# A change to a kernel

A Trainium2 kernel in raw Bass. Each change is traced through the code before it is run; then its result is given, and at the end why.

## The inputs

From the reference program:

~~~python
kernel_name = 'mk_seq_postln_d1_jaxref_r4_eec7fc'
_drawn_inputs = setup_inputs
def setup_inputs(seed: int=0):
    np.random.seed(seed)
    _w = jnp.asarray
    def _L0_attn_setup():
        import jax, jax.numpy as jnp
        import numpy as np
        B, T, C = (2, 512, 256)
        N_HEAD = 16
        HEAD_DIM = C // N_HEAD
        ATTN_MODE = 'local'
        LOCAL_ATTN_CTX = 64
        def build_mask(n, attn_mode, local_attn_ctx):
            i = jnp.arange(n)[:, None]
            j = jnp.arange(n)[None, :]
            causal = j <= i
            if attn_mode == 'all':
                return causal
            if attn_mode == 'local':
                return causal & (j >= i - local_attn_ctx)
            if attn_mode == 'strided':
                return causal & (j % local_attn_ctx == 0)
            raise ValueError(attn_mode)
        key = jax.random.key(seed)
        k1, k2, k3 = jax.random.split(key, 3)
        s = 0.02
        return {'x': jax.random.normal(k1, (B, T, C), dtype=jnp.float32), 'W_attn': jax.random.normal(k2, (C, 3 * C), dtype=jnp.float32) * s, 'b_attn': jnp.zeros((3 * C,), dtype=jnp.float32), 'W_proj': jax.random.normal(k3, (C, C), dtype=jnp.float32) * s, 'b_proj': jnp.zeros((C,), dtype=jnp.float32)}
    _L0_attn_in = _L0_attn_setup()
    def _L0_ffn_setup():
        import jax, jax.numpy as jnp
        import numpy as np
        LN_EPS = 1e-12
        key = jax.random.key(seed)
        ks = jax.random.split(key, 8)
        B, S, H, I, E = (4, 512, 256, 1024, 8)
        sH = 1.0 / np.sqrt(H)
        sI = 1.0 / np.sqrt(I)
        return {'hidden_states': jax.random.normal(ks[0], (B, S, H), dtype=jnp.float32), 'Wr': jax.random.uniform(ks[1], (E, H), jnp.float32, -sH, sH), 'W1': jax.random.uniform(ks[2], (E, H, I), jnp.float32, -sH, sH), 'b1': jax.random.uniform(ks[3], (E, I), jnp.float32, -sH, sH), 'Wo': jax.random.uniform(ks[4], (I, H), jnp.float32, -sI, sI), 'bo': jax.random.uniform(ks[5], (H,), jnp.float32, -sI, sI), 'gamma': jnp.ones((H,), jnp.float32), 'beta': jnp.zeros((H,), jnp.float32)}
    _L0_ffn_in = _L0_ffn_setup()
    _d = {'L0_attn_x': _L0_attn_in['x'], 'L0_attn_W_attn': _L0_attn_in['W_attn'], 'L0_attn_b_attn': _L0_attn_in['b_attn'], 'L0_attn_W_proj': _L0_attn_in['W_proj'], 'L0_attn_b_proj': _L0_attn_in['b_proj'], 'L0_ffn_Wr': _L0_ffn_in['Wr'], 'L0_ffn_W1': _L0_ffn_in['W1'], 'L0_ffn_b1': _L0_ffn_in['b1'], 'L0_ffn_Wo': _L0_ffn_in['Wo'], 'L0_ffn_bo': _L0_ffn_in['bo'], 'L0_ffn_gamma': _L0_ffn_in['gamma'], 'L0_ffn_beta': _L0_ffn_in['beta']}
    _x0 = _d['L0_attn_x']
    _d['L0_attn_x'] = jax.random.normal(jax.random.fold_in(jax.random.key(seed), 1), (2, 2048, 256), dtype=_x0.dtype)
    del _x0
    return _d
def setup_inputs(seed=0):
    import zlib
    import numpy as np
    out = dict(_drawn_inputs(seed))
    spreads = {'L0_attn_b_attn': (0.0, 0.1),
     'L0_attn_b_proj': (0.0, 0.1),
     'L0_ffn_gamma': (1.0, 0.2),
     'L0_ffn_beta': (0.0, 0.1)}
    factors = {'L0_attn_W_attn': 3.177, 'L0_ffn_b1': 8.0, 'L0_ffn_bo': 5.907}
    for name, (base, spread) in spreads.items():
        noise = np.random.default_rng([zlib.crc32(name.encode()), seed]).standard_normal(out[name].shape)
        drawn = base * np.exp(spread * noise) if base else spread * noise
        out[name] = jnp.asarray(drawn.astype(out[name].dtype))
    for name, factor in factors.items():
        out[name] = (out[name] * factor).astype(out[name].dtype)
    return out
~~~

## The kernel

This version passes the check below. Parts that the changes do not touch are left out, as marked.

~~~python
import concourse.bass as bass
from concourse import mybir
from contextlib import ExitStack
def attention_then_routed_ffn(
    nc: bass.Bass,
    x: bass.AP,
    w_attn: bass.AP,
    b_attn: bass.AP,
    w_proj: bass.AP,
    b_proj: bass.AP,
    w_router: bass.AP,
    w1: bass.AP,
# ... lines 13 to 18 left out
):
# ... lines 20 to 23 left out
    AX = mybir.AxisListType
    P = 128
    B, T, C = x.shape
    E, _, I = w1.shape
# ... lines 28 to 32 left out
    TILES = N // P
    SEQ = T // P
    CC = C // P
# ... lines 36 to 41 left out
    LEAD = 4
# ... lines 43 to 53 left out
    W_UP = 64.0
    W_DOWN = 1.0 / W_UP
# ... lines 56 to 61 left out
    UNITS = E * CC
# ... lines 63 to 69 left out
    def wait(eng, sem, count):
        if not isinstance(count, int) or count > 0:
            eng.wait_ge(sem, count)
    ctx = ExitStack()
    with ctx:
        def sb(name, shape, dt):
            return ctx.enter_context(nc.sbuf_tensor(name, shape, dt))
        def sem(name):
            return ctx.enter_context(nc.semaphore(name))
# ... lines 79 to 81 left out
        wp = [sb(f"wp_{s}", [P, CC, C + E], f16) for s in ("hi", "lo")]
# ... lines 83 to 85 left out
        wp_in = w1s[1][:, UNITS - 5, :].bitcast(f32).rearrange("p (k c) -> p k c", c=C)
        wpT = w1s[1][:, UNITS - 6, :].bitcast(f32).rearrange("p (c r) -> p c r", c=CC)
        bvT, bpT = (w1s[1][:, UNITS - 7, n * 2 * C:(n + 1) * 2 * C].bitcast(f32).rearrange("p (k t) -> p k t", k=CC)
# ... lines 89 to 93 left out
        bp = sb("bp", [P, C], f32)
# ... lines 95 to 97 left out
        wr_in = sb("wr_in", [E, C], f32)
        wr_mean = sb("wr_mean", [E, 1], f32)
        lb = sb("lb", [P, E], f32)
        wrT = sb("wrT", [P, CC, E], f32)
# ... lines 102 to 108 left out
        before = sb("before", [P, P], bf16)
# ... lines 110 to 144 left out
        lx = sb("lx", [P, 4, E], f32)
# ... lines 146 to 211 left out
        ps = ctx.enter_context(nc.psum_tensor("ps", [P, 8, 512], f32))
        def ps_x(t):
            return ps[:, 0 if t >= LEAD else 4 + t % 2, 0:CC * P].rearrange("p (k t) -> p k t", k=CC)
        def ps_qk(t):
            return ps[:, 6 if t < LEAD and t % 2 else 0, :].rearrange("p (w m t) -> p w m t", w=2, m=CC)
        ps_proj = ps[:, 1, 0:C + E]
        ps_v = ps[:, 1, 0:C + E]
        ps_s = [ps[:, k, :] for k in (2, 5, 2, 3)]
        ps_t = [ps[:, k, :] for k in (4, 5, 3, 4)]
        ps_num = ps[:, 6, 0:UNITS_T * BLK].rearrange("p (u q) -> p u q", u=UNITS_T)
        ps_den = ps[:, 6, 448:448 + BLK]
# ... lines 223 to 232 stand in the diff
        ps_sx = [ps[:, 6 + k, 0:CC * P].rearrange("p (k t) -> p k t", k=CC) for k in range(2)]
        qk_w_ld, v_w_ld, attn_w_ld = sem("qk_w_ld"), sem("v_w_ld"), sem("attn_w_ld")
        small_ld, ffn_w_ld = sem("small_ld"), sem("ffn_w_ld")
        xin_ld = [sem(f"xin_ld{k}") for k in range(3)]
        rows_st = [sem(f"rows_st{k}") for k in range(2)]
        qk_st = [sem(f"qk_st{k}") for k in range(2)]
# ... lines 239 to 244 left out
        consts_done, consts_step, masks_done, zeros_done, less_step = sem("consts_done"), sem("consts_step"), sem("masks_done"), sem("zeros_done"), sem("less_step")
# ... lines 246 to 248 left out
        whi_done, wlo_done, bqkl_done = sem("whi_done"), sem("wlo_done"), sem("bqkl_done")
        centre_step, turned_out, bias_done, lb_done = sem("centre_step"), sem("turned_out"), sem("bias_done"), sem("lb_done")
        setupT_done, setupT_out = sem("setupT_done"), sem("setupT_out")
        xT_done, xh_done, xl_done = sem("xT_done"), sem("xh_done"), sem("xl_done")
        qk_done, qkh_done, qkl_done = sem("qk_done"), sem("qkh_done"), sem("qkl_done")
        v_done, v_out = sem("v_done"), sem("v_out")
# ... lines 255 to 261 left out
        lx_done, lg_done = sem("lx_done"), sem("lg_done")
# ... lines 263 to 279 left out
        QK_LOADS, ATTN_LOADS, SMALL_LOADS, FFN_LOADS = 2, 3, 2, 4
        QK_STORES, ROW_STORES = 6, 3
        N_CONSTS = 1
        def apart(eng):
            eng.wait_ge(attn_w_ld, 16 * ATTN_LOADS)
        def a_tile(t):
            return 0 <= t < TILES
        def upto(t):
            return min(t + 1, TILES)
        FIRST, LAST = -LEAD, TILES + 2
        def unit(step):
            return step % CC, step // CC, 2 * (step % CC) + step // CC
        def stack_loads(g):
            return sum(4 + 2 * (n > 0) for n in range(g % 2, g + 1, 2))
        def turned(it):
            if it < 0:
                return range(min(it + LEAD + (it > FIRST), LEAD), min(it + LEAD + 2, LEAD))
# ... lines 297 to 315 left out
        def _(sp):
# ... lines 317 to 323 left out
            sp.dma_start(bv[:, :], b_attn[2 * C:3 * C].unsqueeze(0).broadcast_to([P, C])).then_inc(attn_w_ld, 16)
            sp.dma_start(wp_in, w_proj.rearrange("(k p) n -> p k n", p=P)).then_inc(attn_w_ld, 16)
            sp.dma_start(bp[:, :], b_proj.unsqueeze(0).broadcast_to([P, C])).then_inc(attn_w_ld, 16)
# ... lines 327 to 361 left out
            for it in range(FIRST, LAST + 1):
                m = it
                if a_tile(m):
                    sp.wait_ge(v_out, m + 1)
# ... lines 366 to 368 left out
                    if a_tile(m + 1):
# ... lines 370 to 372 left out
                if it % 2 == 0 and a_tile(it + 2):
# ... lines 374 to 376 left out
                if it % 2 == 1 and it > 0 and a_tile(it + 1):
                    stacks_end((it + 1) // 2)
                n = it + LEAD + 2
                if a_tile(n) and n > 2:
                    wait(sp, xT_done, n - 2)
                    wait(sp, y_done, n + 1 - XRING)
                    if 6 <= n < XRING:
                        sp.wait_ge(wlo_done, 2)
                    sp.dma_start(xin[n % XRING], x_rows[n]).then_inc(xin_ld[n % 3], 16)
                n = it + 1
                if a_tile(n):
# ... lines 388 to 390 left out
                if it == FIRST + 2:
# ... lines 392 to 400 left out
                if n % 2 == 1 and a_tile(n):
# ... lines 402 to 445 left out
        def _(pool):
            step = [0]
            def link(ins):
                step[0] += 1
                ins.then_inc(consts_step, 1)
                pool.wait_ge(consts_step, step[0])
# ... lines 452 to 459 left out
                link(nc.gpsimd.affine_select(
                    out=mask_w.rearrange("p (t k) -> p t k", k=P), in_=mask_w.rearrange("p (t k) -> p t k", k=P),
                    compare_op=ALU.is_ge, fill=MASKED, base=base, pattern=[[0, 2], [sign, P]], channel_multiplier=-sign))
            link(nc.gpsimd.memset(ident_w, 0.0))
            link(nc.gpsimd.affine_select(
                out=ident_w.rearrange("p (t k) -> p t k", k=BLK), in_=ident_w.rearrange("p (t k) -> p t k", k=BLK),
# ... lines 466 to 471 stand in the diff
                link(nc.gpsimd.tensor_copy(
                    last_rows[:, b, :, :, :],
                    mask_w[ALIGNED:P, 0:P].unsqueeze(1).unsqueeze(1).broadcast_to([P - ALIGNED, STRIPS, CC, P])))
                link(nc.gpsimd.affine_select(
                    out=last_rows[:, b, :, :, :], in_=last_rows[:, b, :, :, :], compare_op=ALU.not_equal, fill=-ONE,
                    base=ALIGNED - MROWS - STRIPS * b, pattern=[[-1, STRIPS], [-2 * STRIPS, CC], [0, P]],
# ... lines 478 to 531 left out
            count_up(second[:, :].rearrange("p (t h) -> p t h", h=2), [[0, MIXED], [HALF, 2]]).then_inc(consts_done, 1)
            pool.wait_ge(consts_done, N_CONSTS)
# ... lines 534 to 538 left out
            pool.wait_ge(attn_w_ld, 16 * ATTN_LOADS)
            for it in range(FIRST, LAST + 1):
                n = it - 3
                if a_tile(n):
# ... lines 543 to 551 left out
                if a_tile(n):
                    pool.wait_ge(mv_done, n + 1)
                    wait(pool, x1_done, n)
                    nc.gpsimd.tensor_tensor(less_mean[:, :], zero[:, :], meanvar[:, 0:1], ALU.subtract)
                    nc.gpsimd.tensor_tensor(veps[:, :], meanvar[:, 1:2], eps_outer[:, :], ALU.add)\
# ... lines 557 to 560 left out
                    nc.gpsimd.tensor_tensor(shift_by[:, :], less_mean[:, :], rstd[:, :], ALU.mult)\
                        .then_inc(shift_done, 1)
                n = it - 1
                if a_tile(n):
                    if n == 0:
                        pool.wait_ge(bias_done, 1)
                    pool.wait_ge(xT_done, n + 1)
                    nc.gpsimd.tensor_tensor(xin[n % XRING], xin[n % XRING], bp[:, :], ALU.add).then_inc(xrb_done, 1)
                n = it - 2
                if a_tile(n) and n >= 2:
                    wait(pool, disp_st[n % 2], 16 * (n // 2))
                    wait(pool, number_done, n - 2)
                    nc.gpsimd.tensor_tensor(row[n % 2][:, C:ROW], row[n % 2][:, C:ROW], two_tiles[:, :], ALU.add)\
                        .then_inc(number_done, 1)
                n = it - 1
                if a_tile(n):
# ... lines 577 to 580 left out
                    nc.gpsimd.tensor_tensor(attT[1][:, :, :], att[:, :, :], attT[0][:, :, :], ALU.subtract)\
                        .then_inc(al_done, 1)
            pool.wait_ge(ffn_w_ld, 16 * FFN_LOADS)
            def body3(j, p, load, up, down, norm, emit):
                if down:
# ... lines 586 to 588 left out
                    nc.gpsimd.tensor_tensor(x_past[p], xr[p].unsqueeze(1).broadcast_to([P, 2, C]), past_bias[:, :, :], ALU.add)\
                        .then_inc(x_past_done, 1)
                if norm:
                    pool.wait_ge(mva_done, j)
                    wait(pool, z_done, j - 1)
                    nc.gpsimd.tensor_tensor(ve_a[:, :], mv_a[:, 1:2], eps_ffn[:, :], ALU.add)\
# ... lines 595 to 606 left out
                if norm:
                    pool.wait_ge(mvb_done, j)
                    wait(pool, fin_done, j - 1)
                    nc.gpsimd.tensor_tensor(ve_b[:, :], mv_b[:, 1:2], eps_outer[:, :], ALU.add)\
# ... lines 611 to 616 left out
        def _(act):
            act.dma_start(wr_in[:, :], w_router).then_inc(small_ld, 16)
            act.dma_start(b1_in[:, :], b1.rearrange("e (k p) -> (e k) p", p=P)).then_inc(small_ld, 16)
            act.wait_ge(qk_w_ld, 16 * QK_LOADS)
            nc.scalar.activation(wa[0][:, :, 0:2 * C], wa_in[:, :, 0:2 * C], ACT.Copy, scale=W_UP).then_inc(whi_done, 1)
            act.wait_ge(bqk_clear, 1)
            nc.scalar.activation(bqk[0:1, :], bqk_in[:, :], ACT.Copy, scale=W_UP).then_inc(whi_done, 1)
            for it in range(FIRST, LAST + 1):
                def exps(step):
                    u = unit(step)[2]
                    if it == step == 0:
# ... lines 628 to 630 left out
                    act.wait_ge(st_done, 4 * it + step + 1)
                    wait(act, pv_done, 4 * it + step - 3)
                    nc.scalar.activation(probs[:, u, :, :, :], ps_t[step].rearrange("p (i e q) -> p i e q", i=STRIPS, e=2),
                                         ACT.Exp, scale=SCALE).then_inc(exp_done, 1)
                def maxima_rows(b):
                    q = qs[it // 2 % 2][ALIGNED:P, :, it % 2 * P + b * BLK:it % 2 * P + b * BLK + BLK]
                    nc.scalar.activation(q.rearrange("p (i h) n -> p i h n", i=STRIPS),
                                         ps_mx.rearrange("p e m n -> p (e m) n").unsqueeze(1)
                                         .broadcast_to([P - ALIGNED, STRIPS, 2 * CC, BLK]),
                                         ACT.Copy, scale=1.0 / ONE).then_inc(mxT_out, 1)
                new, sent = it + LEAD, it - 3
                for t in turned(it):
                    act.wait_ge(xT_done, t + 1)
                    wait(act, v_done, t - 3)
                    nc.scalar.activation(xT[t % 4][0][:, :, :], ps_x(t), ACT.Copy).then_inc(xh_done, 1)
                n = it - 1
                if a_tile(n):
                    piece, cols = n // 2, slice(n % 2 * I // 2, (n % 2 + 1) * I // 2)
                    act.wait_ge(w1_ld[n % 2], 16 * (n // 2 + 1))
                    nc.scalar.activation(w1s[0][:, piece, cols], w1_in[:, cols], ACT.Copy, scale=W_UP)\
                        .then_inc(w1h_done, 1)
                if a_tile(sent):
# ... lines 653 to 655 left out
                    nc.scalar.activation(row[sent % 2][:, 0:C], y[sent % 2][:, :], ACT.Identity, bias=shift_by[:, :], scale=rstd[:, :])\
                        .then_inc(x1_done, 1)
                if it == FIRST + 1:
                    act.wait_ge(v_w_ld, 16)
                    nc.scalar.activation(wa[0][:, :, 2 * C:3 * C], wa_in[:, :, 2 * C:3 * C], ACT.Copy, scale=W_UP)\
                        .then_inc(whi_done, 1)
                if it == FIRST + 2:
                    act.wait_ge(setupT_done, 1)
                    ps_wrT = ps[:, 1, 0:CC * E].rearrange("p (k e) -> p k e", k=CC)
# ... lines 665 to 675 stand in the diff
                        .then_inc(whi_done, 1)
                if a_tile(it + 1):
                    m = it + 1
                    act.wait_ge(v_done, m + 1)
                    if m == 0:
                        act.wait_ge(consts_done, N_CONSTS)
# ... lines 682 to 687 stand in the diff
                cur = a_tile(it)
                if cur:
                    act.wait_ge(mxT_done, it + 1)
                    maxima_rows(0)
                    maxima_rows(1)
                    exps(0)
                n = it - 1
                if a_tile(n):
                    act.wait_ge(rdenT_done, n + 1)
                    wait(act, att_done, n)
                    nc.scalar.activation(rdenT[:, :, :], ps_rden, ACT.Copy).then_inc(rdenT_out, 1)
                if a_tile(new):
                    act.wait_ge(qk_done, new + 1)
                    wait(act, qk_st[new // 2 % 2], 16 * QK_STORES * (new // 4))
                    nc.scalar.activation(qk[new // 2 % 2][0][:, :, :, new % 2 * P:new % 2 * P + P].rearrange("p w m t -> p (w m) t"),
                                         ps_qk(new).rearrange("p w m t -> p (w m) t"), ACT.Copy, scale=W_DOWN)\
                        .then_inc(qkh_done, 1)
                if it == FIRST + 1:
                    act.wait_ge(last_done, 1)
                    for e, t in ((0, 0), (0, 1), (1, 0), (1, 1)):
                        last = nc.scalar.activation(window_rows(0, 0, e, t), last_rows[:, 0, :, :, :], ACT.Copy)
                    last.then_inc(window_done[0], 1)
                if cur:
                    exps(1)
# ... lines 712 to 717 stand in the diff
                    wait(act, h_done, 2 * j + 2)
                    nc.scalar.activation(sT[p][0][:, :, :], ps_sx[p], ACT.Copy).then_inc(sh_done, 1)
                if up:
                    if j + 1 == TILES:
                        act.wait_ge(slots_known, 2)
                    owners = [act.value_load(expert[0:1, n:n + 1], min_val=0, max_val=E - 1) for n in entries(j + 1)]
                    width = P // len(owners)
                    wait(act, hl_done, 2 * j)
                    for half in range(2):
                        act.wait_ge(h_done, 2 * j + 3 + half)
                        ics = range(half * IC // 2, (half + 1) * IC // 2)
                        for ic in ics:
                            col = (ic % (IC // 2)) * P
                            for n, e in enumerate(owners):
                                last = nc.scalar.activation(
                                    g[1 - p][:, ic, n * width:(n + 1) * width],
                                    ps_h[1 - p][:, half, col + n * width:col + (n + 1) * width], ACT.Gelu,
                                    bias=b1T[:, bass.ds(e * IC + ic, 1)], scale=W_DOWN)
# ... lines 736 to 738 left out
                        nc.scalar.activation(h[1 - p][0][:, ics[0]:ics[-1] + 1, :],
                                             g[1 - p][:, ics[0]:ics[-1] + 1, :], ACT.Copy).then_inc(hh_done, 1)
# ... lines 741 to 744 left out
        def _(dve):
            dve.wait_ge(ident_done, 1)
            nc.vector.tensor_reduce(less[:, :], ident[:, 1:P:4], AX.X, ALU.add).then_inc(less_step, 1)
            dve.wait_ge(less_step, 1)
            nc.vector.tensor_scalar(less[:, :], less[:, :], -1.0, None, ALU.mult).then_inc(less_step, 1)
            dve.wait_ge(less_step, 2)
            nc.vector.memset(ks[0][0:ALIGNED, 0, :, 0:BLK], 0.0).then_inc(zeros_done, 1)
            dve.wait_ge(whi_done, 1)
            for k in range(CC):
# ... lines 754 to 765 stand in the diff
                        return
                    u = unit(step)[2]
                    dve.wait_ge(s_done, 4 * it + step + 1)
                    wait(dve, mxT_done, it - 1)
                    at = MROWS - ALIGNED + STRIPS * u
                    nc.vector.tensor_reduce(mx[it % 2][:, at:at + STRIPS],
                                            ps_s[step].rearrange("p (i k) -> p i k", k=P), AX.X, ALU.max)\
                        .then_inc(mx_done, 1)
                new, done, old = it + LEAD, it - 1, it - 2
                def router_x(m):
                    dve.wait_ge(v_out, m + 1)
                    wait(dve, lg_done, m - 3)
                    nc.vector.tensor_tensor(lx[:, m % 4, :], ps_v[:, C:C + E], lb[:, :], ALU.add).then_inc(lx_done, 1)
                maxima(0)
                maxima(1)
                for t in turned(it):
                    dve.wait_ge(xh_done, t + 1)
                    wait(dve, v_done, t - 3)
                    nc.vector.tensor_tensor(xT[t % 4][1][:, :, :], ps_x(t), xT[t % 4][0][:, :, :], ALU.subtract)\
                        .then_inc(xl_done, 1)
                if a_tile(old):
# ... lines 787 to 789 left out
                    nc.vector.scalar_tensor_tensor(y[old % 2][:, :], ps_proj[:, 0:C], W_DOWN, xin[old % XRING],
                                                   ALU.mult, ALU.add).then_inc(y_done, 1)
                    dve.wait_ge(lx_done, old + 1)
                    wait(dve, pick_done, old)
                    nc.vector.tensor_tensor(logits[:, :], ps_proj[:, C:C + E], lx[:, old % 4, :], ALU.add).then_inc(lg_done, 1)
                    dve.wait_ge(y_done, old + 1)
                    nc.vector.bn_stats(stats[:, :], y[old % 2][:, :]).then_inc(bn_done, 1)
                    apart(dve)
                    dve.wait_ge(bn_done, old + 1)
                    wait(dve, rstd_done, old)
                    nc.vector.bn_aggr(meanvar[:, :], stats[:, :]).then_inc(mv_done, 1)
                if it == FIRST:
# ... lines 802 to 809 stand in the diff
                    wait(dve, rdenp_done, done)
                    nc.vector.reciprocal(rden[:, :], ps_den).then_inc(rden_done, 1)
                    dve.wait_ge(rden_done, done + 1)
                    nc.vector.tensor_copy(rden_hi[:, :], rden[:, :]).then_inc(rdenh_done, 1)
# ... lines 814 to 820 stand in the diff
                    nc.vector.tensor_reduce(top[:, :], logits[:, :], AX.X, ALU.max).then_inc(top_done, 1)
                    dve.wait_ge(top_done, old + 1)
                    nc.vector.scalar_tensor_tensor(pick[:, :], logits[:, :], top[:, :], desc[:, :],
                                                   ALU.is_equal, ALU.mult).then_inc(pick_done, 1)
                    dve.wait_ge(pick_done, old + 1)
                    nc.vector.tensor_reduce(first[:, :], pick[:, :], AX.X, ALU.max).then_inc(first_done, 1)
# ... lines 827 to 830 left out
                if a_tile(done):
                    piece, cols = done // 2, slice(done % 2 * I // 2, (done % 2 + 1) * I // 2)
                    dve.wait_ge(w1h_done, done + 1)
                    nc.vector.scalar_tensor_tensor(w1s[1][:, piece, cols], w1_in[:, cols], W_UP,
                                                   w1s[0][:, piece, cols], ALU.mult, ALU.subtract)\
                        .then_inc(w1l_done, 1)
                if a_tile(old):
                    dve.wait_ge(rank_done, old + 1)
                    nc.vector.tensor_tensor(place[old % 2][:, :, :], ps_rank,
                                            place[1 - old % 2][:, 1:2, :].broadcast_to([P, 2, E]), ALU.add)\
# ... lines 841 to 843 left out
                    nc.vector.tensor_tensor(placed[:, :], place[old % 2][:, 0, :], onehot[:, :], ALU.mult)\
# ... lines 845 to 848 left out
                    nc.vector.tensor_reduce(slot_of[old % 2][:, :], placed[:, :], AX.X, ALU.max).then_inc(slot_done, 1)
                if a_tile(done):
                    dve.wait_ge(rdenT_out, done + 1)
                    wait(dve, al_done, done)
                    nc.vector.tensor_tensor(att[:, :, :], ps_num, rdenT[:, :, :], ALU.mult).then_inc(att_done, 1)
                if a_tile(new):
# ... lines 855 to 858 left out
                    nc.vector.scalar_tensor_tensor(lo, ps_qk(new).rearrange("p w m t -> p (w m) t"), W_DOWN, hi,
                                                   ALU.mult, ALU.subtract)\
                        .then_inc(qkl_done, 1)
                if it == FIRST + 1:
# ... lines 863 to 866 left out
                    dve.wait_ge(whi_done, 3)
                    for k in range(CC):
                        last = nc.vector.scalar_tensor_tensor(wa[1][:, k, 2 * C:3 * C], wa_in[:, k, 2 * C:3 * C], W_UP,
                                                              wa[0][:, k, 2 * C:3 * C], ALU.mult, ALU.subtract)
                    last.then_inc(wlo_done, 1)
                if it == FIRST + 2:
                    dve.wait_ge(setupT_out, 1)
                    nc.vector.scalar_tensor_tensor(wa[1][:, :, 3 * C:3 * C + E],
                                                   ps[:, 1, 0:CC * E].rearrange("p (k e) -> p k e", k=CC), W_UP,
                                                   wa[0][:, :, 3 * C:3 * C + E], ALU.mult, ALU.subtract).then_inc(wlo_done, 1)
# ... lines 877 to 896 stand in the diff
                                                   wo[0][:, wo_piece(it), :], ALU.mult, ALU.subtract).then_inc(wlo_done, 1)
            step = [0]
            def link(ins):
                step[0] += 1
                ins.then_inc(table_step, 1)
                dve.wait_ge(table_step, step[0])
            dve.wait_ge(place_done, TILES)
            nc.vector.tensor_copy(pad_at[:, :], next_slot[0:1, :]).then_inc(pads_known, 1)
            link(nc.vector.tensor_tensor(total[:, :], next_slot[0:1, :], region_at[:, :], ALU.subtract))
# ... lines 906 to 909 left out
            nc.vector.tensor_reduce(halves[:, :], over, AX.X, ALU.add)
            nc.vector.tensor_reduce(tiles_up[:, :], over[:, :, 0:2 * TILES:2], AX.X, ALU.add)
            link(nc.vector.tensor_reduce(count[:, 0:E], full_runs, AX.X, ALU.add))
            link(nc.vector.tensor_tensor(count[:, 2 * E:3 * E], halves[:, :], tiles_up[:, :], ALU.subtract))
            link(nc.vector.tensor_tensor(count[:, E:2 * E], count[:, 2 * E:3 * E], count[:, 0:E], ALU.subtract))
            link(nc.vector.tensor_tensor(count[:, 2 * E:3 * E], tiles_up[:, :], count[:, 2 * E:3 * E], ALU.subtract))
            nc.vector.scalar_tensor_tensor(
                begin[:, E:3 * E].rearrange("p (a e) -> p a e", a=2), count[:, 0:E].unsqueeze(1).broadcast_to([1, 2, E]),
                float(P), region_at[:, :].unsqueeze(1).broadcast_to([1, 2, E]), ALU.mult, ALU.add)
            link(nc.vector.tensor_tensor_scan(upto_s[:, 1:SOURCES + 1], ones_e[:, :], count[:, :], 0.0, ALU.mult, ALU.add))
            link(nc.vector.scalar_tensor_tensor(shift[:, :], upto_s[:, :], -float(P), begin[:, :], ALU.mult, ALU.add))
            nc.vector.tensor_tensor(skip[:, :], shift[:, 1:SOURCES + 1], shift[:, 0:SOURCES], ALU.subtract)
            def place_runs(number, passed, skips, a, b):
# ... lines 923 to 925 left out
                link(nc.vector.tensor_tensor(skips, passed, skip[:, :].unsqueeze(1).broadcast_to([1, n, SOURCES]), ALU.mult))
                link(nc.vector.tensor_reduce(offset[:, a:b], skips, AX.X, ALU.add))
                link(nc.vector.scalar_tensor_tensor(base_f[:, a:b], number, float(P), offset[:, a:b], ALU.mult, ALU.add))
            def name_experts(passed, a, b):
                link(nc.vector.tensor_reduce(expert_f[:, a:b], passed[:, :, 0:SOURCES - 1], AX.X, ALU.add))
                for n in (E, 2 * E):
                    link(nc.vector.scalar_tensor_tensor(expert_f[:, a:b], passed[:, :, n - 1], -float(E), expert_f[:, a:b],
                                                        ALU.mult, ALU.add))
# ... lines 934 to 937 left out
            link(nc.vector.tensor_scalar(cut[:, :], upto_s[:, 2 * E:2 * E + 1], -float(TILES), 0.0, ALU.add, ALU.max))
            nc.vector.tensor_scalar(cut2[:, :], cut[:, :], 2.0, float(TILES), ALU.mult, ALU.add)
            link(nc.vector.tensor_scalar(taken[:, :], half_up[:, :], cut[:, :], -1.0, ALU.min, ALU.mult))
            nc.vector.tensor_tensor(tail_no[:, :], half_no[:, :], taken[:, :], ALU.add)
            link(nc.vector.scalar_tensor_tensor(in_run[:, :], half_no[:, :], cut2[:, :], second[:, :], ALU.is_lt, ALU.mult))
            place_runs(tail_no[:, :], past_t, skipped_t, TILES, ENTRIES)
            link(nc.vector.tensor_tensor(base_f[:, TILES:ENTRIES], base_f[:, TILES:ENTRIES], in_run[:, :], ALU.add))
            nc.vector.tensor_copy(base[:, TILES:ENTRIES], base_f[:, TILES:ENTRIES]).then_inc(bases_known, 1)
            name_experts(past_t, TILES, ENTRIES)
            def body3(j, p, load, up, down, norm, emit):
                def split(t, buf, half):
# ... lines 949 to 951 left out
                    nc.vector.tensor_tensor(h[buf][1][:, a:b, :], g[buf][:, a:b, :], h[buf][0][:, a:b, :],
                                            ALU.subtract).then_inc(hl_done, 1)
                if norm:
# ... lines 955 to 957 left out
                    nc.vector.scalar_tensor_tensor(y2, ps_y[1 - p], W_DOWN, xbo[1 - p],
                                                   ALU.mult, ALU.add).then_inc(y2_done, 1)
# ... lines 960 to 967 left out
                if emit:
                    dve.wait_ge(rsb_done, j - 1)
                    wait(dve, out_st[p], 16 * ((j - 2) // 2))
                    nc.vector.tensor_scalar(fin[p], z, mv_b[:, 0:1], rs_b[:, :],
                                            ALU.subtract, ALU.mult).then_inc(fin_done, 1)
                if load:
                    dve.wait_ge(sh_done, j + 3)
                    wait(dve, h_done, 2 * j + 2)
                    nc.vector.tensor_tensor(sT[p][1][:, :, :], ps_sx[p], sT[p][0][:, :, :], ALU.subtract)\
                        .then_inc(sl_done, 1)
                if norm:
# ... lines 979 to 984 left out
                    nc.vector.scalar_tensor_tensor(ng, y2, mv_a[:, 0:1], gam[:, :],
                                                   ALU.subtract, ALU.mult).then_inc(ng_done, 1)
# ... lines 987 to 989 left out
                    nc.vector.scalar_tensor_tensor(z, ng, rs_a[:, :], xbe[1 - p],
                                                   ALU.mult, ALU.add).then_inc(z_done, 1)
# ... lines 992 to 1001 left out
        def _(pe):
            mm = nc.tensor.matmul
            def product(dst, left, right, start=True, stop=True):
                terms = [(l, r) for k in range(len(left)) for l, r in
                         ((left[k][0], right[k][0]), (left[k][1], right[k][0]), (left[k][0], right[k][1]))]
                for n, (l, r) in enumerate(terms):
                    last = mm(dst, l, r, start=start and n == 0, stop=stop and n == len(terms) - 1)
# ... lines 1009 to 1014 left out
            for it in range(FIRST, LAST + 1):
                def scores(step):
                    if not a_tile(it):
                        return
                    c, b, u = unit(step)
# ... lines 1020 to 1025 stand in the diff
                    if step in (1, 3):
                        wait(pe, exp_done, 4 * (it - 1) + (2 if step == 1 else 3))
                    if step == 2:
                        pe.wait_ge(mx_done, 4 * it + 1)
                    first = first_block(it, b)
                    if first:
                        mm(ps_s[step].rearrange("p (i k) -> p i k", i=STRIPS), ones_b[0:1, :],
                           shut[:, :].unsqueeze(1).broadcast_to([1, STRIPS, P]),
                           start=True, stop=False, skip_group_check=True)
                    for i in range(STRIPS):
                        for e in range(2):
                            last = mm(ps_s[step][BLK * e:BLK * e + BLK, i * P:(i + 1) * P],
# ... lines 1038 to 1041 left out
                def scores_t(step):
                    if not a_tile(it):
                        return
                    c, b, u = unit(step)
                    pe.wait_ge(mxT_out, 2 * it + b + 1)
                    if step in (0, 3):
                        wait(pe, exp_done, 4 * it + step // 3)
                    first = first_block(it, b)
                    if first:
                        mm(ps_t[step].rearrange("p (i q) -> p i q", i=STRIPS), shut[:, :],
                           ones_b[0:1, :].unsqueeze(1).broadcast_to([1, STRIPS, P]),
                           start=True, stop=False, skip_group_check=True)
                    for i in range(STRIPS):
                        for e in range(2):
                            at = i * P + e * BLK
                            last = mm(ps_t[step][:, at:at + BLK], keys(it, c, i, e, b), queries(it, c, i, e, b),
                                      start=i + e == 0 and not first, stop=i + e == STRIPS, skip_group_check=True)
                    last.then_inc(st_done, 1)
                done, old, new = it - 1, it - 2, it + LEAD
                def values(step):
                    if not a_tile(done):
                        return
                    c, b, u = unit(step)
                    pe.wait_ge(exp_done, 4 * done + step + 1)
                    if step == 0:
                        pe.wait_ge(vtop_ld[done % 2], 16 * (done // 2 + 1))
# ... lines 1068 to 1073 stand in the diff
                            mm(ps_num[32 * i:32 * i + 32, u, :], v[:, STRIPS * c + i, HD * e:HD * e + 2 * HD],
                               probs[:, u, i, e, :], start=step + e == 0, stop=e == 1,
                               tile_position=(0, 32 * i), skip_group_check=True)
                        for i in range(STRIPS):
                            last = mm(ps_den[32 * i:32 * i + 32, :], sel[:, 2 * u + e, :], probs[:, u, i, e, :],
                                      start=False, stop=step == UNITS_T - 1 and e == 1,
# ... lines 1080 to 1095 left out
                if a_tile(old):
                    pe.wait_ge(al_done, old + 1)
                    wait(pe, v_out, upto(it))
                    wait(pe, lx_done, upto(it))
                    wait(pe, place_done, old)
                    if old == 0:
                        pe.wait_ge(wlo_done, 4)
                    product(ps_proj, [tuple(attT[s][:, 2 * c:2 * c + 2, :].rearrange("p b q -> p (b q)") for s in range(2))
                                      for c in range(CC)],
                            [(wp[0][:, c, :], wp[1][:, c, :]) for c in range(CC)]).then_inc(proj_done, 1)
                scores(2)
                scores(3)
                values(2)
                values(3)
                if a_tile(it + 1):
                    m = it + 1
# ... lines 1112 to 1119 stand in the diff
                        last = nc.tensor.transpose(ps_mx[:, :, m, :], mx[it % 2][:, :], ident_b[:, :])
                    last.then_inc(mxT_done, 1)
                def queries_keys(ms):
                    if not a_tile(new):
                        return
                    if ms[0] == 0:
                        pe.wait_ge(xl_done, new + 1)
                        if it == FIRST:
                            pe.wait_ge(wlo_done, 1)
# ... lines 1129 to 1131 left out
                    for m in ms:
# ... lines 1133 to 1135 left out
                                [(xT[new % 4][0][:, k, :], xT[new % 4][1][:, k, :]) for k in range(CC)], stop=False)
                        if it == FIRST and m == 0:
                            pe.wait_ge(bqkl_done, 1)
                        last = mm(dst, bqk[:, cols], ones16[:, :], start=False, stop=True)
                    if ms[-1] == 2 * CC - 1:
                        last.then_inc(qk_done, 1)
# ... lines 1142 to 1147 stand in the diff
                            last = mm(ps_rden[r, u, :], spread[:, u, r], rden_parts[:, :], start=True, stop=True,
                                      tile_position=(0, 32 * i), skip_group_check=True)
                    last.then_inc(rdenT_done, 1)
                queries_keys((3,))
                if it == FIRST:
                    pe.wait_ge(small_ld, 16 * SMALL_LOADS)
                    pe.wait_ge(centre_step, 3)
                    for k in range(CC):
                        nc.tensor.transpose(ps[:, 1, k * E:(k + 1) * E], wr_in[:, k * P:(k + 1) * P], ident[0:E, 0:E])
                    nc.tensor.transpose(ps[:, 1, P:P + E * IC], b1_in[:, :], ident[0:E * IC, 0:E * IC])\
                        .then_inc(setupT_done, 1)
                if it == FIRST + 2:
                    pe.wait_ge(attn_w_ld, 16 * ATTN_LOADS)
                    for c in range(CC):
                        for k in range(CC):
                            nc.tensor.transpose(ps_wpT[:, c, k * P:(k + 1) * P], wp_in[:, k, c * P:(c + 1) * P], ident[:, :])
# ... lines 1164 to 1188 stand in the diff
                    pe.wait_ge(lx_done, upto(it + 1))
                    mm(ps_rank[:, 0, :], before[:, :], onehot[:, :], start=True, stop=True)
                    mm(ps_rank[:, 1, :], ones_b[:, :], onehot[:, :], start=True, stop=True).then_inc(rank_done, 1)
                scores_t(2)
                scores_t(3)
            TURNS, AHEAD = 17, 3
            def body3(j, p, load, up, down, norm, emit):
# ... lines 1196 to 1211 left out
                def output(first, last):
                    for n in range(first, last):
# ... lines 1214 to 1216 left out
                        ins = mm(ps_y[p], h[p][hs][:, ic, :], wo[ws][:, ic, :], start=n == 0, stop=n == 3 * IC - 1)
# ... lines 1218 to 1221 left out
                for ic in range(IC):
# ... lines 1223 to 1225 left out
                    for part in range(CC):
                        if up:
                            m, ks_in = (part, range(CC)) if len(owners) > 1 else (0, (part,))
                            at = slice(m * width, (m + 1) * width)
                            for k in ks_in:
                                for n, (ws, ss) in enumerate(((0, 0), (1, 0), (0, 1))):
                                    up_ins = mm(ps_h[1 - p][:, half, col + m * width:col + (m + 1) * width],
# ... lines 1233 to 1243 left out
            pe.wait_ge(wlo_done, 3 + WO_PIECES)
# ... lines 1245 to 1266 left out
~~~

## The check

Each version is built for the chip and then run in the instruction-level simulator with its race detector on. The run must end, and the outputs must be finite and agree with the reference within bounds. A version can fail by a data race, a semaphore race, a deadlock, NaN or inf, wrong values, a read of memory that it has not written, or a refusal by the build. The simulator fills memory that was never written with NaN and refuses most reads of bytes that still belong to an earlier tile.

## Change 1, to the kernel above

~~~diff
--- before.py
+++ after.py
@@ -223,10 +223,10 @@
         ps_rden = ps[:, 7, 0:UNITS_T * BLK].rearrange("p (u q) -> p u q", u=UNITS_T)
         ps_rank = ps[:, 1, 320:320 + 2 * E].rearrange("p (a e) -> p a e", a=2)
         ps_wpT = ps[:, 2, :].rearrange("p (c r) -> p c r", c=CC)
-        ps_bT = [ps[:, b, 0:C].rearrange("p (k t) -> p k t", k=CC) for b in (3, 2)]
-        ps_bp = ps[:, 3, C:2 * C]
-        ps_wr = ps[:, 7, 320:320 + CC * E].rearrange("p (k e) -> p k e", k=CC)
-        ps_lb = ps[:, 7, 384:384 + E]
+        ps_bT = [ps[:, b, 0:C].rearrange("p (k t) -> p k t", k=CC) for b in (3, 6)]
+        ps_bp = ps[:, 6, C:2 * C]
+        ps_wr = ps[:, 7, 0:CC * E].rearrange("p (k e) -> p k e", k=CC)
+        ps_lb = ps[:, 6, C:C + E]
         ps_mx = ps[0:P - ALIGNED, 2, 0:P].bitcast(bf16).rearrange("p (e m n) -> p e m n", e=2, m=CC)
         ps_h = [ps[:, 2 * k:2 * k + 2, :] for k in range(2)]
         ps_y = [ps[:, 4 + k, 0:C] for k in range(2)]
@@ -466,6 +466,7 @@
                 compare_op=ALU.not_equal, fill=ONE, base=0, pattern=[[0, 4], [-1, BLK]], channel_multiplier=1))
             nc.gpsimd.memset(zero[:, :], 0.0).then_inc(masks_done, 1)
             pool.wait_ge(masks_done, 1)
+            pool.wait_ge(wlo_done, 1)
             link(nc.gpsimd.affine_select(out=mask_w[ALIGNED:P, 0:P], in_=mask_w[ALIGNED:P, 0:P], compare_op=ALU.is_ge,
                                          fill=0.0, base=MROWS - ALIGNED - 1, pattern=[[0, P]], channel_multiplier=-1))
             for b in range(2):
@@ -665,11 +666,6 @@
                     nc.scalar.activation(wa[0][:, :, 3 * C:3 * C + E], ps_wrT, ACT.Copy, scale=W_UP)
                     nc.scalar.activation(wrT[:, :, :], ps_wrT, ACT.Copy)
                     nc.scalar.activation(b1T[:, :], ps[:, 1, P:P + E * IC], ACT.Copy).then_inc(setupT_out, 1)
-                if it == FIRST + 3:
-                    act.wait_ge(setupT_done, 3)
-                    nc.scalar.activation(wp[0][:, :, C:C + E], ps_wr, ACT.Copy, scale=W_UP)
-                    act.wait_ge(attn_w_ld, 16 * ATTN_LOADS)
-                    nc.scalar.activation(wp[0][:, :, 0:C], wp_in, ACT.Copy, scale=W_UP).then_inc(whi_done, 1)
                 if wo_piece(it):
                     act.wait_ge(ffn_w_ld, 16 * FFN_LOADS)
                     nc.scalar.activation(wo[0][:, wo_piece(it), :], wo_in[:, wo_piece(it), :], ACT.Copy, scale=W_UP)\
@@ -682,6 +678,8 @@
                     wait(act, pv_done, 4 * (m - VRING) + 4)
                     wait(act, vtop_ld[m % 2], 16 * ((m - VRING) // 2 + 1))
                     wait(act, vlow_ld[(m + 1) % 2], 16 * ((m - VRING) // 2 + 1))
+                    if m == 0:
+                        nc.scalar.activation(lx[:, 0, :], ps_v[:, C:C + E], ACT.Copy)
                     nc.scalar.activation(
                         v_odd[m % VRING][:, :, :].rearrange("p s (e d) -> p s e d", d=HD)[:, :, 0:3:2, :],
                         ps_v[:, 0:C].rearrange("p (s e d) -> p s e d", e=2, d=HD), ACT.Copy).then_inc(v_out, 1)
@@ -712,6 +710,11 @@
                 if cur:
                     exps(2)
                     exps(3)
+                if it == 0:
+                    act.wait_ge(setupT_done, 3)
+                    nc.scalar.activation(wp[0][:, :, C:C + E], ps_wr, ACT.Copy, scale=W_UP)
+                    act.wait_ge(attn_w_ld, 16 * ATTN_LOADS)
+                    nc.scalar.activation(wp[0][:, :, 0:C], wp_in, ACT.Copy, scale=W_UP).then_inc(whi_done, 1)
             def body3(j, p, load, up, down, norm, emit):
                 if load:
                     act.wait_ge(sT_done, j + 3)
@@ -754,12 +757,6 @@
                 last = nc.vector.scalar_tensor_tensor(wa[1][:, k, 0:2 * C], wa_in[:, k, 0:2 * C], W_UP, wa[0][:, k, 0:2 * C],
                                                       ALU.mult, ALU.subtract)
             last.then_inc(wlo_done, 1)
-            dve.wait_ge(small_ld, 16 * SMALL_LOADS)
-            nc.vector.tensor_reduce(wr_mean[:, :], wr_in[:, :], AX.X, ALU.add).then_inc(centre_step, 1)
-            dve.wait_ge(centre_step, 1)
-            nc.vector.tensor_scalar(wr_mean[:, :], wr_mean[:, :], 1.0 / C, None, ALU.mult).then_inc(centre_step, 1)
-            dve.wait_ge(centre_step, 2)
-            nc.vector.tensor_scalar(wr_in[:, :], wr_in[:, :], wr_mean[:, :], None, ALU.subtract).then_inc(centre_step, 1)
             for it in range(FIRST, LAST + 1):
                 def maxima(step):
                     if not a_tile(it):
@@ -802,8 +799,23 @@
                     dve.wait_ge(whi_done, 2)
                     nc.vector.scalar_tensor_tensor(bqk[32:33, :], bqk_in[:, :], W_UP, bqk[0:1, :],
                                                    ALU.mult, ALU.subtract).then_inc(bqkl_done, 1)
+                    dve.wait_ge(small_ld, 16 * SMALL_LOADS)
+                    nc.vector.tensor_reduce(wr_mean[:, :], wr_in[:, :], AX.X, ALU.add).then_inc(centre_step, 1)
+                    dve.wait_ge(centre_step, 1)
+                    nc.vector.tensor_scalar(wr_mean[:, :], wr_mean[:, :], 1.0 / C, None, ALU.mult).then_inc(centre_step, 1)
+                    dve.wait_ge(centre_step, 2)
+                    nc.vector.tensor_scalar(wr_in[:, :], wr_in[:, :], wr_mean[:, :], None, ALU.subtract).then_inc(centre_step, 1)
+                if it == 1:
+                    dve.wait_ge(whi_done, 4)
+                    nc.vector.scalar_tensor_tensor(wp[1][:, :, C:C + E], ps_wr, W_UP, wp[0][:, :, C:C + E],
+                                                   ALU.mult, ALU.subtract)
+                    nc.vector.scalar_tensor_tensor(wp[1][:, :, 0:C], wp_in, W_UP, wp[0][:, :, 0:C],
+                                                   ALU.mult, ALU.subtract).then_inc(wlo_done, 1)
                 maxima(2)
                 maxima(3)
+                if it == 0:
+                    dve.wait_ge(setupT_done, 3)
+                    nc.vector.tensor_tensor(bp[:, :], ps_bp, bp[:, :], ALU.add).then_inc(bias_done, 1)
                 if a_tile(done):
                     dve.wait_ge(pv_done, 4 * done + 4)
                     wait(dve, rdenT_done, done)
@@ -814,7 +826,7 @@
                     dve.wait_ge(rdenh_done, done + 1)
                     nc.vector.scalar_tensor_tensor(rden_parts[:, :], rden_hi[:, :], less[:, :], rden[:, :],
                                                    ALU.mult, ALU.add).then_inc(rdenp_done, 1)
-                if a_tile(it + 1) and it + 1 > 0:
+                if a_tile(it + 1) and it + 1 > 1:
                     router_x(it + 1)
                 if a_tile(old):
                     dve.wait_ge(lg_done, old + 1)
@@ -877,20 +889,15 @@
                     dve.wait_ge(setupT_done, 2)
                     nc.vector.tensor_copy(wpT, ps_wpT)
                     nc.vector.tensor_copy(bvT, ps_bT[0]).then_inc(turned_out, 1)
-                if it == FIRST + 3:
-                    dve.wait_ge(setupT_done, 3)
-                    nc.vector.tensor_tensor(bp[:, :], ps_bp, bp[:, :], ALU.add).then_inc(bias_done, 1)
-                    dve.wait_ge(whi_done, 4)
-                    nc.vector.scalar_tensor_tensor(wp[1][:, :, C:C + E], ps_wr, W_UP, wp[0][:, :, C:C + E],
-                                                   ALU.mult, ALU.subtract)
-                    nc.vector.scalar_tensor_tensor(wp[1][:, :, 0:C], wp_in, W_UP, wp[0][:, :, 0:C],
-                                                   ALU.mult, ALU.subtract).then_inc(wlo_done, 1)
+                if it == 0:
                     dve.wait_ge(setupT_done, 4)
                     nc.vector.tensor_copy(bpT, ps_bT[1]).then_inc(turned_out, 1)
                     dve.wait_ge(setupT_done, 5)
                     nc.vector.tensor_scalar(lb[:, :], ps_lb, W_UP, None, ALU.mult).then_inc(lb_done, 1)
                     dve.wait_ge(lb_done, 1)
-                    router_x(0)
+                    dve.wait_ge(v_out, 1)
+                    nc.vector.tensor_tensor(lx[:, 0, :], lx[:, 0, :], lb[:, :], ALU.add).then_inc(lx_done, 1)
+                    router_x(1)
                 if wo_piece(it):
                     dve.wait_ge(whi_done, 5 + it - WO_AT)
                     nc.vector.scalar_tensor_tensor(wo[1][:, wo_piece(it), :], wo_in[:, wo_piece(it), :], W_UP,
@@ -1020,6 +1027,9 @@
                     if step == 0:
                         pe.wait_ge(stack_ld[it // 2 % 2], 16 * stack_loads(it // 2))
                         wait(pe, mxT_out, 2 * it)
+                    if it == step == 0:
+                        pe.wait_ge(consts_done, N_CONSTS)
+                        pe.wait_ge(turned_out, 1)
                     if it in (0, 2) and step == 0:
                         pe.wait_ge(rows_st[it // 2], 16 * ROW_STORES)
                         pe.wait_ge(window_done[it // 2], 2)
@@ -1068,6 +1078,8 @@
                         if done > 0:
                             pe.wait_ge(vlow_ld[done % 2], 16 * ((done + 1) // 2))
                         wait(pe, att_done, done)
+                        if done == 0:
+                            pe.wait_ge(lb_done, 1)
                     v = (v_odd if b else v_even)[done % VRING]
                     for e in range(2):
                         for i in range(STRIPS):
@@ -1112,8 +1124,19 @@
                     if m == 0:
                         pe.wait_ge(wlo_done, 3)
                     wait(pe, lg_done, old + 1)
+                    wait(pe, v_out, m)
+                    if m > 1:
+                        pe.wait_ge(lx_done, m)
                     product(ps_v, [(xT[m % 4][0][:, k, :], xT[m % 4][1][:, k, :]) for k in range(CC)],
                             [(wa[0][:, k, 2 * C:3 * C + E], wa[1][:, k, 2 * C:3 * C + E]) for k in range(CC)]).then_inc(v_done, 1)
+                if it == 0:
+                    pe.wait_ge(setupT_out, 1)
+                    for k in range(CC):
+                        for c in range(CC):
+                            mm(ps_wr[:, k, :], wpT[:, c, k * P:(k + 1) * P], wrT[:, c, :], start=c == 0, stop=c == CC - 1)
+                    for k in range(CC):
+                        last = mm(ps_bp, bvT[:, k, :], wp_in[:, k, :], start=k == 0, stop=k == CC - 1)
+                    last.then_inc(setupT_done, 1)
                 if a_tile(it):
                     pe.wait_ge(mx_done, 4 * it + 4)
                     for m in range(CC):
@@ -1142,6 +1165,8 @@
                 queries_keys((0, 1, 2))
                 if a_tile(done):
                     pe.wait_ge(rdenp_done, done + 1)
+                    if done == 0:
+                        pe.wait_ge(wlo_done, 4)
                     for u in range(UNITS_T):
                         for i in range(STRIPS):
                             r = slice(32 * i, 32 * i + 32)
@@ -1164,25 +1189,18 @@
                     for k in range(CC):
                         last = nc.tensor.transpose(ps_bT[0][:, k, :], bv[:, k * P:(k + 1) * P], ident[:, :])
                     last.then_inc(setupT_done, 1)
-                if it == FIRST + 3:
-                    pe.wait_ge(turned_out, 1)
-                    pe.wait_ge(setupT_out, 1)
-                    for k in range(CC):
-                        for c in range(CC):
-                            mm(ps_wr[:, k, :], wpT[:, c, k * P:(k + 1) * P], wrT[:, c, :], start=c == 0, stop=c == CC - 1)
-                    for k in range(CC):
-                        last = mm(ps_bp, bvT[:, k, :], wp_in[:, k, :], start=k == 0, stop=k == CC - 1)
-                    last.then_inc(setupT_done, 1)
+                if it == 0:
                     pe.wait_ge(bias_done, 1)
                     for k in range(CC):
                         last = nc.tensor.transpose(ps_bT[1][:, k, :], bp[:, k * P:(k + 1) * P], ident[:, :])
                     last.then_inc(setupT_done, 1)
+                scores_t(0)
+                scores_t(1)
+                if it == 0:
                     pe.wait_ge(turned_out, 2)
                     for k in range(CC):
                         last = mm(ps_lb, bpT[:, k, :], wrT[:, k, :], start=k == 0, stop=k == CC - 1)
                     last.then_inc(setupT_done, 1)
-                scores_t(0)
-                scores_t(1)
                 if a_tile(old):
                     pe.wait_ge(onehot_done, old + 1)
                     pe.wait_ge(v_out, upto(it + 1))
~~~

### Trace

1. Hunks, in order.
- PSUM views: `ps_bT[1]` goes from bank 2 to bank 6 columns 0:256. `ps_bp` goes from bank 3 to bank 6 columns 256:512. `ps_wr` moves to bank 7 columns 0:16, `ps_lb` to bank 6 columns 256:264.
- Pool: new `wait_ge(wlo_done, 1)` before the `mask_w` select.
- ACT: the `wp[0]` block moves from FIRST+3 = -1 to the end of it 0. A new copy of `ps_v[:, C:C+E]` into `lx[:, 0, :]` is added at m = 0.
- DVE: router centring moves into it = FIRST; `wp[1]` to it 1; `bp` add to it 0 after `maxima(3)`; `bpT`, `lb`, `lx[0]` and `router_x(1)` to the tail of it 0.
- PE: new waits on `consts_done`, `turned_out` 1, `lb_done` 1, `v_out`, `lx_done`, `wlo_done` 4. The setup products are spread over it 0.

2. Centring. PE still waits `centre_step` 3 at FIRST, after `queries_keys((3,))`. DVE reaches centring after `whi_done` 2, which ACT raises before its loop, and `small_ld`, which ACT issues first. The block's own waits sit between its three dependent instructions. PE's `queries_keys` needs `bqkl_done`, raised just before. No cycle among the printed lines.

3. Pool. `wlo_done` 1 comes from DVE's pre-loop block, which needs `ident_done`, `less_step` and `whi_done` 1. ACT's first increment of `whi_done` needs only `qk_w_ld`. Could Pool owe `ident_done` later than this wait? Its producer is among left-out lines. `less` reads `ident`, and Pool's lines before this point include left-out ones, so no printed line shows a cycle.

4. Bank 6 before it 0. `ps_qk(3)` uses bank 6 at it -1. Does the `ps_bp` product at it 0 overwrite it too early? PE has passed `scores(2)`, which waits `mx_done` 1. DVE issues `maxima(0)` of it 0 after `qkl` of tile 3, which subtracts the ACT-written `hi`; the exact `qkh_done` wait is left out. DVE is strict FIFO by the Trainium skill's PSUM page, and the DVE low half consumes ACT's high half, so both readers of bank 6 are behind that increment. Closed on the printed dependency.

5. Bank 6 within it 0. PE writes `ps_bp`, `setupT_done` = 3. DVE adds into `bp`, `bias_done` = 1. PE waits it, then transposes into `ps_bT[1]`, `setupT_done` = 4. DVE copies `bpT`, `turned_out` = 2. PE waits it, writes `ps_lb`, `setupT_done` = 5. DVE scales into `lb`, `lb_done` = 1. The next user is `values(0)` at it 1 (`ps_num`, `ps_den`), held by `lb_done` 1. Each start flag clears the bank's bits, but every earlier group there is already finished.

6. Bank 7. `ps_wr` has 16 columns; the k = 0 group is complete before k = 1 starts. Readers are ACT (end of it 0) and DVE (it 1, after `whi_done` 4). The next writer is `ps_rden` at it 1, held by `wlo_done` 4. The two readers are serialized by `whi_done`, so no bank collision. `ps_sx` comes only in `body3`.

7. Banks 2 and 3. `ps_wpT` and `ps_bT[0]` are written at FIRST+2 and copied out under `turned_out` 1. The first scores at it 0 write bank 2, and bank 3 at step 3; the new `wait_ge(turned_out, 1)` at `it == step == 0` replaces the wait removed with FIRST+3. Constants are covered by the new `consts_done` wait.

8. Bank 1. Setup transposes at FIRST are read by ACT (`setupT_out`) and DVE (`wlo_done` 3); PE waits `wlo_done` 3 for m = 0. ACT copies columns 256:264 into `lx` slot 0, then evacuates V and raises `v_out` 1. ACT is strict FIFO, so that count covers the copy. `ps_v(1)` at it 0 waits `v_out` 1, so it cannot clobber tile 0's logits. `ps_v(2)` at it 1 waits `v_out` 2 and `lx_done` 2. `lx_done` 2 comes from `router_x(1)` at DVE's it 0 tail, reading bank 1 after `v_out` 2. A middle trip, it 5: m = 6, `lx_done` 6 comes from `router_x(6)`? That call raises the seventh count.

9. Correction of the count: tiles 0..5 give six increments, the sixth from `router_x(5)` at it 4. So m = 6 waits exactly for the previous tile. At the last trip, it = 30 makes m = 31, which needs 31 counts from tiles 0..30. Balanced.

10. Values of `lx[0]`. The old form was `ps_v + lb`. The new one is fp32 copy, then `lx + lb` with `lb` scaled by W_UP; ACT Copy carries no scale, so scaling matches. DVE waits `v_out` 1 and `lb_done` 1. Slot 0 is next written for m = 4 behind `lg_done` 1. Operands are f32 PSUM to SBUF on ACT, legal.

11. Deadlock trace at it 0. PE: scores 0 to 3, V(1), setup products (3), then `mx_done` 4. DVE does all four maxima before it waits `setupT_done` 3, so `mx_done` 4 arrives. PE then transposes mx, runs queries_keys, and waits `bias_done` 1, given directly after `maxima(3)`. Next come bT transposes, then `scores_t(0)` and `(1)`, then `turned_out` 2.

12. Does `turned_out` 2 need anything PE has not issued? DVE must first pass `qkl` of tile 4, which needs ACT's `qkh`, after `exps(0)`, which needs `st_done` 1. `scores_t(0)` is already issued before the wait, its `mxT_out` coming from ACT after `mxT_done` 1. So it resolves. Had `scores_t` stayed behind the `ps_lb` wait, this would cycle; the split avoids it. `v_out` 2, needed by `router_x(1)`, is raised by ACT before `exps(0)`.

13. ACT's tail waits `setupT_done` 3, already met, and gives `whi_done` 4. At it 1 DVE's maxima 0 and 1 need PE scores, whose `exp_done` waits of 2 and 3 ACT meets in it 0. Then `whi_done` 4 gives `wlo_done` 4, ahead of `rdenp_done` 1 on DVE, so PE's rden wait is met.

14. Counts shared with `wo` pieces: DVE waits of the form `5 + it - WO_AT` need wp's fourth increment first. With WO_AT at 1 or later, both engines keep that order; its value is left out. The wait for `wlo_done` 4 at old == 0 (it 2) is then sound.

15. Storage lifetime. `wp_in`, `wpT`, `bvT`, `bpT` lie in `w1s[1]` pieces 11, 10 and 9 (UNITS = 16). DVE first writes piece 9 at done = 18, it 19. The last setup read is at it 1. `bp` is read by Pool at it 1 after `bias_done` 1. `wr_in` and `wrT` are separate tensors. Whether left-out SP lines wait on a setup semaphore early cannot be read here.

16. Weighing. The riskiest new access is the `ps_bp` write into bank 6 beside the late `ps_qk(3)` readers. It closes through `pe.wait_ge(mx_done, 4 * it + 1)`; leaving the bank closes through `pe.wait_ge(lb_done, 1)`. Remaining risk is in unseen lines (WO_AT, `ident_done`, SP waits). No printed line leads to a failure, so the forecast is that the version passes.

Verdict before the run: it passes the check (chance of passing: 82 in 100).

### Result

The version passed the check.

## Why change 1 passed

A near version failed with a data race:

~~~text
PsumBankConflict: PSUM bank conflict (core 0): PE WRITE(ps) and the earlier DVE READ(ps) both use PSUM bank 6, partitions 0-31, and nothing orders them: the earlier instruction is DVE instruction #35 and engine PE is only synchronized with DVE instructions through #34.
Prior Instruction I-8494 : DVE TensorScalarPtr wait:S[setupT_done]>=5 out=[dt.float32@lb_set:[[8, 128], [1, 8]]] in=[dt.float32@ps_set+3328:[[4096, 128], [1, 8]], 64] op0=AluOpType.mult reverse0=False op1=AluOpType.bypass reverse1=False apply_transpose=False is_tensor_scalar_addr=False is_scalar_tensor_tensor=False is_tensor_tensor_scan=False negate_second_output=False  update:S[lb_done]++1
[cut]
~~~

From that version to this one:

~~~diff
--- before.py
+++ after.py
@@ -1079,4 +1079,6 @@
                             pe.wait_ge(vlow_ld[done % 2], 16 * ((done + 1) // 2))
                         wait(pe, att_done, done)
+                        if done == 0:
+                            pe.wait_ge(lb_done, 1)
                     v = (v_odd if b else v_even)[done % VRING]
                     for e in range(2):
~~~

The easiest place to break is where bank 6 passes from setup to attention. Change 1 puts `ps_lb` in bank 6, at `ps[:, 6, C:C + E]`, and DVE reads it in the tail of it 0 with `tensor_scalar(lb[:, :], ps_lb, ...)`. At it 1, `values(0)` makes PE write `ps_num` and then `ps_den` in that bank.

The other waits printed for `values(0)` at `done == 0` are `exp_done` and `vtop_ld`; `wait(pe, att_done, done)` has count 0 and emits nothing. Before `values(0)`, PE's last other printed wait on the DVE setup chain is `turned_out` 2, raised by the `bpT` copy, one instruction before the `lb` read.

The near version lacks `pe.wait_ge(lb_done, 1)`, and its message says exactly this. DVE #35 reads `ps_set+3328`, that is 6 × 512 + 256, and updates `lb_done`, while PE is synchronized only through #34. The PE writer is not printed; likely it is the first `ps_num` matmul. The added wait orders it after the read.

The rule is in the message and in the Trainium skill's PSUM page: different engines must be ordered by bank × quadrant, even on disjoint columns. The near version on a chip: not run.

The trace in hindsight. The forecast was right. Step 5 decided it: it names `ps_num` and `ps_den` at it 1 as the next user of bank 6, "held by `lb_done` 1".

Step 13 is false in "maxima 0 and 1 need PE scores, whose `exp_done` waits of 2 and 3": those maxima need scores 0 and 1, and only step 1 waits, for 2; the wait for 3 belongs to `scores(3)`. Step 8's doubt about `router_x(6)` is rightly corrected in step 9: the sixth count comes from `router_x(5)` at it 4.

Steps 3 (`ident_done`), 4 (the exact `qkh_done` wait), 14 (`WO_AT`) and 15 (SP waits) rested on left-out lines. The pass settles these doubts for the simulator only.

To carry over. When a setup product moves into a PSUM bank that the main loop uses, find its last reader on another engine and check that the bank's next PE writer is ordered after that read, for example by a wait on that reader's own semaphore or on one that a later compute instruction of the reader's engine raises; a wait on the one raised an instruction earlier is not enough by itself.
